# Respread the w3 weight transposes over the first pair's groups, two banks each, and move the router one group later

A Trainium2 kernel in raw Bass, reviewed for correctness before it was run.

## The reference

~~~python
import numpy as np
import jax
import jax.numpy as jnp
def _softmax(x, axis=-1):
    return jax.nn.softmax(x, axis=axis)
def _gelu(x):
    return jax.nn.gelu(x, approximate=True)
def _silu(x):
    return jax.nn.silu(x)
def _sigmoid(x):
    return jax.nn.sigmoid(x)
def _layernorm(x, axis=-1, eps=1e-05):
    m = jnp.mean(x, axis=axis, keepdims=True)
    v = jnp.var(x, axis=axis, keepdims=True)
    return (x - m) / jnp.sqrt(v + eps)
def _scatter_add(tgt, idx, src, axis=0):
    return tgt.at[idx].add(src)
def _segment_sum(src, seg, n):
    return jax.ops.segment_sum(src, seg, n)
kernel_name = 'mk_flamingo_gated_d1_seqx_r2_16b317'
def setup_inputs(seed: int=0):
    np.random.seed(seed)
    _w = jnp.asarray
    def _rec_inputs():
        import jax
        import jax.numpy as jnp
        _rk = jax.random.key(seed)
        x = -0.0003929 + 0.9999 * jax.random.normal(jax.random.fold_in(_rk, 1), (16, 256, 1024), jnp.float32)
        _lenS = 256 - jax.random.randint(jax.random.fold_in(_rk, 7), (16,), 0, max(1, 256 // 4) + 1, jnp.int32)
        _lenS2 = 256 - jax.random.randint(jax.random.fold_in(_rk, 8), (16,), 0, max(1, 256 // 4) + 1, jnp.int32)
        _ctx_1024P = jax.random.normal(jax.random.fold_in(_rk, 11), (16, 16, 512), jnp.float32)
        _ctx_1024c = jax.random.dirichlet(jax.random.fold_in(_rk, 511), 0.3 * jnp.ones((16,), jnp.float32), (16, 256))
        _ctx_1024t = jnp.einsum('bsk,bkd->bsd', _ctx_1024c, _ctx_1024P)
        _ctx_1024t = _ctx_1024t * jax.lax.rsqrt(jnp.mean(jnp.square(_ctx_1024t)) + 1e-12) * 0.953939
        ctx_1024 = 4.13588e-05 + 0.999923 * (_ctx_1024t + 0.3 * jax.random.normal(jax.random.fold_in(_rk, 611), (16, 256, 512), jnp.float32))
        _validS = jnp.arange(256)[None, :] < _lenS[:, None]
        _validS2 = jnp.arange(256)[None, :] < _lenS2[:, None]
        _causal = jnp.tril(jnp.ones((256, 256), dtype=bool))
        mask_Bx1x2048_ff1 = jnp.where(jnp.ones((16, 1, 1024), dtype=bool), 1.0, 0.0).astype(jnp.float32)
        mask_Bx1x1024_ff1 = jnp.where(jnp.ones((16, 1, 512), dtype=bool), 1.0, 0.0).astype(jnp.float32)
        _g = jax.random.normal(jax.random.fold_in(_rk, 9001), (2, 1), jnp.float32)
        _g = jnp.sign(_g) * jnp.maximum(jnp.abs(_g), 1.0) + (_g == 0) * 1.0
        g_xattn = _g[0]
        g_ffn = _g[1]
        return (x, ctx_1024, mask_Bx1x2048_ff1, mask_Bx1x1024_ff1, g_xattn, g_ffn)
    x, ctx_1024, mask_Bx1x2048_ff1, mask_Bx1x1024_ff1, g_xattn, g_ffn = _rec_inputs()
    def _L0_xattn_setup():
        import jax, jax.numpy as jnp
        import numpy as np
        B, E, COND, TX, TY, H = (16, 256, 256, 1024, 512, 8)
        D = E // H
        SCALE = float(E // H ** 0.5)
        EPS = 1e-05
        def _ws(w):
            m = w.mean(axis=1, keepdims=True)
            v = w.var(axis=1, keepdims=True)
            return (w - m) * jax.lax.rsqrt(v + EPS)
        def _conv(x, w, b, mask):
            out = jnp.einsum('oc,bct->bot', _ws(w), x) + b[None, :, None]
            return out * mask
        key = jax.random.key(seed)
        ks = jax.random.split(key, 12)
        inp = {'x': jax.random.normal(ks[0], (B, E, TX), jnp.float32), 'y': jax.random.normal(ks[1], (B, COND, TY), jnp.float32), 'mask': jnp.ones((B, 1, TX), jnp.float32), 'mask_cond': jnp.ones((B, 1, TY), jnp.float32), 'wq': jax.random.normal(ks[2], (E, COND), jnp.float32) * 0.02, 'bq': jnp.zeros((E,), jnp.float32), 'wk': jax.random.normal(ks[3], (E, COND), jnp.float32) * 0.02, 'bk': jnp.zeros((E,), jnp.float32), 'wv': jax.random.normal(ks[4], (E, E), jnp.float32) * 0.02, 'bv': jnp.zeros((E,), jnp.float32), 'wo': jax.random.normal(ks[5], (E, E), jnp.float32) * 0.02, 'bo': jnp.zeros((E,), jnp.float32), 'gamma': jnp.ones((E,), jnp.float32), 'beta': jnp.zeros((E,), jnp.float32)}
        return inp
    _L0_xattn_all = _L0_xattn_setup()
    _L0_xattn_in = {k: v for k, v in _L0_xattn_all.items() if k in ('wq', 'bq', 'wk', 'bk', 'wv', 'bv', 'wo', 'bo', 'gamma', 'beta')}
    del _L0_xattn_all
    def _L0_ffn_setup():
        import jax, jax.numpy as jnp
        import numpy as np
        TOP_K = 2
        key = jax.random.key(seed)
        ks = jax.random.split(key, 5)
        B, S, D, INTER, E = (4, 1024, 1024, 1024, 8)
        x = jax.random.normal(ks[0], (B, S, D), dtype=jnp.float32)
        w1 = jax.random.normal(ks[1], (INTER, D), dtype=jnp.float32) * (1.0 / np.sqrt(D))
        w3 = jax.random.normal(ks[2], (INTER, INTER), dtype=jnp.float32) * (1.0 / np.sqrt(INTER))
        w2 = jax.random.normal(ks[3], (D, INTER), dtype=jnp.float32) * (1.0 / np.sqrt(INTER))
        wr = jax.random.normal(ks[4], (E, D), dtype=jnp.float32) * (1.0 / np.sqrt(D))
        return {'x': x, 'w1': w1, 'w3': w3, 'w2': w2, 'wr': wr}
    _L0_ffn_all = _L0_ffn_setup()
    _L0_ffn_in = {k: v for k, v in _L0_ffn_all.items() if k in ('w1', 'w3', 'w2', 'wr')}
    del _L0_ffn_all
    return {'x': x, 'ctx_1024': ctx_1024, 'mask_Bx1x2048_ff1': mask_Bx1x2048_ff1, 'mask_Bx1x1024_ff1': mask_Bx1x1024_ff1, 'g_xattn': g_xattn, 'g_ffn': g_ffn, 'L0_xattn_wq': _L0_xattn_in['wq'], 'L0_xattn_bq': _L0_xattn_in['bq'], 'L0_xattn_wk': _L0_xattn_in['wk'], 'L0_xattn_bk': _L0_xattn_in['bk'], 'L0_xattn_wv': _L0_xattn_in['wv'], 'L0_xattn_bv': _L0_xattn_in['bv'], 'L0_xattn_wo': _L0_xattn_in['wo'], 'L0_xattn_bo': _L0_xattn_in['bo'], 'L0_xattn_gamma': _L0_xattn_in['gamma'], 'L0_xattn_beta': _L0_xattn_in['beta'], 'L0_ffn_w1': _L0_ffn_in['w1'], 'L0_ffn_w3': _L0_ffn_in['w3'], 'L0_ffn_w2': _L0_ffn_in['w2'], 'L0_ffn_wr': _L0_ffn_in['wr']}
def reference(x, ctx_1024, mask_Bx1x2048_ff1, mask_Bx1x1024_ff1, g_xattn, g_ffn, L0_xattn_wq, L0_xattn_bq, L0_xattn_wk, L0_xattn_bk, L0_xattn_wv, L0_xattn_bv, L0_xattn_wo, L0_xattn_bo, L0_xattn_gamma, L0_xattn_beta, L0_ffn_w1, L0_ffn_w3, L0_ffn_w2, L0_ffn_wr):
    import jax
    import jax.numpy as jnp
    def _L0_xattn_ref(x, y, mask, mask_cond, wq, bq, wk, bk, wv, bv, wo, bo, gamma, beta):
        import jax, jax.numpy as jnp
        import numpy as np
        B, E, COND, TX, TY, H = (16, 256, 256, 1024, 512, 8)
        D = E // H
        SCALE = float(E // H ** 0.5)
        EPS = 1e-05
        def _ws(w):
            m = w.mean(axis=1, keepdims=True)
            v = w.var(axis=1, keepdims=True)
            return (w - m) * jax.lax.rsqrt(v + EPS)
        def _conv(x, w, b, mask):
            out = jnp.einsum('oc,bct->bot', _ws(w), x) + b[None, :, None]
            return out * mask
        q = _conv(y, wq, bq, mask_cond)
        k = _conv(y, wk, bk, mask_cond)
        v = _conv(x, wv, bv, mask)
        split = lambda t: t.reshape(t.shape[0], H, D, t.shape[-1])
        q, k, v = (split(q), split(k), split(v))
        scores = jax.nn.softmax(jnp.einsum('bhdt,bhet->bhde', q, k) / SCALE, axis=-1)
        out = jnp.einsum('bhde,bhet->bhdt', scores, v)
        out = out.reshape(out.shape[0], E, -1)
        out = _conv(out, wo, bo, mask) + x
        mu = out.mean(axis=1, keepdims=True)
        var = out.var(axis=1, keepdims=True)
        out = (out - mu) * jax.lax.rsqrt(var + EPS) * gamma[None, :, None] + beta[None, :, None]
        return out * mask
    def _L0_ffn_ref(x, w1, w3, w2, wr):
        import jax, jax.numpy as jnp
        import numpy as np
        TOP_K = 2
        B, S, D = x.shape
        xr = x.reshape(-1, D)
        route_probs = jax.nn.softmax(xr @ wr.T, axis=-1)
        routes_k, indices_k = jax.lax.top_k(route_probs, TOP_K)
        gates = routes_k / jnp.sum(routes_k, axis=-1, keepdims=True)
        h = jax.nn.silu(xr @ w1.T)
        h = jax.nn.silu(h @ w3.T)
        h = h @ w2.T
        out = jnp.zeros_like(xr)
        for k in range(TOP_K):
            out = out.at[indices_k[:, k]].add(gates[:, k:k + 1] * h)
        return out.reshape(B, S, D)
    x = x + jnp.tanh(g_xattn[0]) * _L0_xattn_ref(_layernorm(x, axis=-1), ctx_1024, mask_Bx1x2048_ff1, mask_Bx1x1024_ff1, L0_xattn_wq, L0_xattn_bq, L0_xattn_wk, L0_xattn_bk, L0_xattn_wv, L0_xattn_bv, L0_xattn_wo, L0_xattn_bo, L0_xattn_gamma, L0_xattn_beta)
    x = x + jnp.tanh(g_ffn[0]) * _L0_ffn_ref(_layernorm(x, axis=-1), L0_ffn_w1, L0_ffn_w3, L0_ffn_w2, L0_ffn_wr)
    return x
_drawn_inputs = setup_inputs
def setup_inputs(seed=0):
    import zlib
    import numpy as np
    out = dict(_drawn_inputs(seed))
    spreads = {'L0_xattn_bq': (0.0, 0.8),
     'L0_xattn_bk': (0.0, 0.8),
     'L0_xattn_bv': (0.0, 0.8),
     'L0_xattn_bo': (0.0, 0.8),
     'L0_xattn_gamma': (1.0, 0.2),
     'L0_xattn_beta': (0.0, 0.399)}
    factors = {}
    for name, (base, spread) in spreads.items():
        noise = np.random.default_rng([zlib.crc32(name.encode()), seed]).standard_normal(out[name].shape)
        drawn = base * np.exp(spread * noise) if base else spread * noise
        out[name] = jnp.asarray(drawn.astype(out[name].dtype))
    for name, factor in factors.items():
        out[name] = (out[name] * factor).astype(out[name].dtype)
    return out
~~~

## The kernel before

This version passed the check below.

Parts that the change does not touch are left out, as marked.

~~~python
from contextlib import ExitStack
import concourse.bass as bass
from concourse import mybir
ALU = mybir.AluOpType
ACT = mybir.ActivationFunctionType
AX = mybir.AxisListType
F32 = mybir.dt.float32
F16 = mybir.dt.float16
I32 = mybir.dt.int32
U32 = mybir.dt.uint32
RMAX = bass.bass_isa.ReduceOp.max
P = 128
NB = 16
S = 256
T = 1024
TC = 512
HD = 32
NE = 8
CH = S // P
TT = T // P
CT = TC // P
PAIRS = NB // 2
TOK = 2 * S
FT = T // P
KT = TOK // P
GROUPS = FT + 2 * KT
STAGES = 15
EPS = 1e-5
SCORE = 1.0 / float(S // 8 ** 0.5)
XS = 1024.0
WS = 1024.0
MS = 8.0
SMALL = 16 * 15
W1_TR = range(3, 7)
W3_BANKS = {1: (2, 0), 2: (2, 0), 3: (2, 0), 4: (2, 1), 5: (2, 1), 6: (2, 0), 7: (2, 0)}
ROUTER = 7
H1S = 2.0 ** -21
H2S = 2.0 ** -26
def build(nc, a, out):
    ctx = ExitStack()
    def sb(name, shape, dt=F32):
        return ctx.enter_context(nc.sbuf_tensor(name, shape, dt))
    def sem(name):
        return ctx.enter_context(nc.semaphore(name))
    def need(eng, s, count):
        if isinstance(count, int) and count <= 0:
            return
        eng.wait_ge(s, count)
    def w3_banks(g, late):
        if g not in W3_BANKS:
            return ()
        start = 16 + sum(sum(W3_BANKS[n]) for n in W3_BANKS if n < g) + late * W3_BANKS[g][0]
        return range(start, start + W3_BANKS[g][late])
    def first_pair(j):
        return isinstance(j, int) and j == 0
    def token_stages(j):
        return (12, 14) if first_pair(j) else (13, 14)
    with ctx:
        w1b = sb("w1b", [P, FT, 2, T], F16)
        w3b = sb("w3b", [P, FT, 2, T], F16)
        w1_hi, w1_lo, w3_hi, w3_lo = w1b[:, :, 0], w1b[:, :, 1], w3b[:, :, 0], w3b[:, :, 1]
        w1f, w3f = (w[:, :, :, :].rearrange("p k a t -> p (k a t)").bitcast(F32) for w in (w1b, w3b))
        w1n, w3n = (w.rearrange("p (k f c) -> p k f c", k=FT, f=FT) for w in (w1f, w3f))
        w2t = w1f.rearrange("p (t n) -> p t n", t=FT)
        xt_hi = sb("xt_hi", [P, TT, TOK], F16)
        xt_lo = sb("xt_lo", [P, TT, TOK], F16)
        h1_hi = sb("h1_hi", [P, FT, TOK], F16)
        h1_lo = sb("h1_lo", [P, FT, TOK], F16)
        xbuf = sb("xbuf", [P, 2, 2, CH, T], F32)
        xa = [xbuf[:, 0, b] for b in range(2)]
        xs = [xbuf[:, 1, b] for b in range(2)]
        w2st = xbuf[:, :, :, :, :].rearrange("p a b c t -> p (a b c) t")
        x_hi = sb("x_hi", [P, 2, CH, T], F16)
        x_lo = sb("x_lo", [P, 2, CH, T], F16)
        ya = sb("ya", [P, CH, TC])
        y_hi = [x_hi[:, b, 0, :].rearrange("p (c t) -> p c t", c=CH) for b in range(2)]
        y_lo = [x_hi[:, b, 1, :].rearrange("p (c t) -> p c t", c=CH) for b in range(2)]
        ub = sb("ub", [P, 2, 2048])
        qk = [ub[:, b, :].rearrange("p (t n) -> p t n", t=CT) for b in range(2)]
        u = [ub[:, b, :].rearrange("p (t n) -> p t n", t=TT) for b in range(2)]
        mrow = sb("mrow", [P, T])
        mtmp = sb("mtmp", [P, TC])
        act_t = sb("act_t", [P, 2, TOK])
        h2_hi = sb("h2_hi", [P, 3, TOK], F16)
        h2_lo = sb("h2_lo", [P, 3, TOK], F16)
        sblk = sb("sblk", [P, 2, CH, P])
        t1 = sb("t1", [P, CH, S])
        m_hi = sb("m_hi", [P, 2, CH, S], F16)
        m_lo = sb("m_lo", [P, 2, CH, S], F16)
        cb = sb("cb", [P, 2, S])
        bo_b = sb("bo_b", [P, S])
        qkb_b = sb("qkb_b", [P, 2 * S])
        wqk_hi = sb("wqk_hi", [P, CH, 2 * S], F16)
        wqk_lo = sb("wqk_lo", [P, CH, 2 * S], F16)
        wo_t = sb("wo_t", [P, CH, S])
        wv_n = sb("wv_n", [P, CH, S])
        bv_b = sb("bv_b", [P, CH, P])
        wr_t = sb("wr_t", [P, FT, 2 * NE], F16)
        acc = sb("acc", [P, FT, 2 * NE])
        ident = sb("ident", [P, P])
        mtab = sb("mtab", [P, PAIRS, 56])
        mcur = sb("mcur", [P, 56])
        m1c = mcur[:, 0:16].rearrange("p (b t) -> p b t", b=2)
        m2c = mcur[:, 16:32].rearrange("p (b t) -> p b t", b=2)
# ... lines 105 to 139 left out
        bank = [ctx.enter_context(nc.psum_tensor(f"bank{n}", [P, 512], F32)) for n in range(8)]
# ... lines 141 to 146 left out
        names = """y_in mrow_in w1a_in w1b_in w3a_in w3b_in small_in
            ident_set s_zero sc_zero w_part w_max w_all w_clamp w_bits w_scale w_tr w_hi w_lo wr_tr wr_hi wr_lo
            ws_stat ws_mv ws_var ws_rstd ws_coef ws_norm ws_tr ws_copy ws_lo
            mask_tr mask_copy mask_sq tg_set gcol_set bias_set fs_part fs_set
# ... lines 151 to 185 left out
        def _(sp):
# ... lines 187 to 202 left out
            def pair(j, last=False):
                load_x(j)
                for q in (2 * j + 1,) if last else (2 * j + 1, 2 * j + 2):
                    load_y(q)
                    load_mask(q)
# ... lines 208 to 213 left out
            sp.wait_ge(sm["small_in"], SMALL)
            for w, dst in (("w1", w1n), ("w3", w3n)):
                for k in range(FT):
                    sp.dma_start(dst[:, k], a[w].rearrange("(f p) (k c) -> k p f c", p=P, c=P)[k])\
# ... lines 218 to 234 left out
        def _(pool):
# ... lines 236 to 247 left out
            def coefs(q, mvt, cot, n, eps, scale, what, used, mask=None):
                s_mv, s_var, s_rstd, s_coef = (sm[what + x] for x in ("_mv", "_var", "_rstd", "_coef"))
                pool.wait_ge(s_mv, q + 1)
                if used is not None:
                    need(pool, *used)
                pool.tensor_tensor(cot[:, 1, 0:n], mvt[:, 0:n, 0], minus[:, 0:n], ALU.mult)
# ... lines 254 to 256 left out
                if mask is None:
                    pool.tensor_tensor(cot[:, 2, 0:n], cot[:, 0, 0:n], nhalf[:, 0:n], ALU.pow).then_inc(s_rstd, 1)
                else:
                    pool.tensor_tensor(cot[:, 4, 0:n], cot[:, 0, 0:n], nhalf[:, 0:n], ALU.pow)\
                        .then_inc(sm["cn_mask"], 1)
# ... lines 262 to 277 left out
            def add_beta(q, b):
                for n in range(4):
                    c, h = n // 2, slice(TC * (n % 2), TC * (n % 2) + TC)
                    if n == 0:
# ... lines 282 to 284 left out
                        need(pool, sm["xpre_ready"], q)
                    else:
                        pool.wait_ge(sm["mtmp_step"], 7 * q + 2 * n)
                    pool.tensor_tensor(mtmp[:, :], mrow[:, h], gcol[:, 1, c:c + 1].broadcast_to([P, TC]), ALU.mult)\
                        .then_inc(sm["mtmp_step"], 1)
                    pool.wait_ge(sm["mtmp_step"], 7 * q + 2 * n + 1)
                    pool.tensor_tensor(xa[b][:, c, h], xa[b][:, c, h], mtmp[:, :], ALU.add)\
                        .then_inc(sm["mtmp_step" if n < 3 else "xpre_ready"], 1)
            def attention(j, s, context=True):
                if s in (0, 1) and context:
                    y_largest(2 * j + s, s)
                if s == 1 and first_pair(j):
                    largest(1, 0)
                if s in (3, 4) and not first_pair(j):
                    ln1(2 * j + s - 3)
                if s in (2, 4):
# ... lines 301 to 305 left out
                if s in (5, 6):
                    x_low(2 * j + s - 5, s - 5)
                if s in ((1, 2) if first_pair(j) else (7, 8)):
                    b = s - (1 if first_pair(j) else 7)
                    add_beta(2 * j + b, b)
                if s in (7, 8):
# ... lines 312 to 330 left out
        def _(pe):
            def prepare():
# ... lines 333 to 341 left out
                for n in range(3):
                    for r in range(4):
                        w, o, c = (r // 2, r % 2, n) if n < 2 else (3, r % 2, r // 2)
                        last = pe.transpose(att[n][:, P * r:P * r + P], ws[:, 2 * w + o, P * c:P * c + P], ident[:, :])
                    last.then_inc(sm["ws_tr"], 1)
                pe.wait_ge(sm["ws_copy"], 3)
                pe.wait_ge(sm["ws_lo"], 2)
            def weight(i):
                src, n = (w1n, w3n)[i // 16], i % 16
                if i == 0:
                    pe.wait_ge(sm["mask_copy"], 1)
                    pe.wait_ge(sm["wr_lo"], 1)
                if n == 0:
                    for half in "ab":
                        pe.wait_ge(sm[f"w{1 + 2 * (i // 16)}{half}_in"], 64)
                need(pe, sm["w_lo"], i - 3 if i < 16 else i - 1)
                bk = wbk[i % 4] if i < 16 else wbk[2 + i % 2]
                for r in range(4):
                    last = pe.transpose(bk[:, P * r:P * r + P], src[:, n // 2, 4 * (n % 2) + r, :], ident[:, :])
# ... lines 361 to 389 left out
            def times_value(q, b):
                pe.wait_ge(sm["t1_evac"], q + 1)
                need(pe, *((sm["sm_copy"], q + 2) if b == 0 else (sm["mt_lo"], q)))
                for c in range(CH):
                    for g in range(CH):
# ... lines 395 to 418 left out
            def attention_back(q, b, n):
                pe.wait_ge(sm["v_ready"], TT * q + 4 * (n % 2) + 4)
                if b == 1:
                    need(pe, sm["x2_ready"], 4 * q + n - 3)
                else:
                    need(pe, sm["u_ready"], TT * (q + 1) + 5 + n)
                for r in range(4):
# ... lines 426 to 428 left out
            def tokens_transposed(q, b, n):
                if n == 0:
                    pe.wait_ge(sm["xs2_ready"], q + 1)
                if b == 1:
                    need(pe, sm["xt_lo_set"], 4 * q + n - 3)
                else:
                    need(pe, sm["x2_ready"], 4 * (q + 1) + n + 1)
                for r in range(4):
# ... lines 437 to 439 left out
            def attention(j, s, d):
                b = s % 2
                if s == 0 and d in (3, 5, 6, 7):
                    project(2 * j, 0, (3, 5, 6, 7).index(d))
                elif s == 2 and d in (2, 4, 6, 7):
                    project(2 * j + 1, 1, (2, 4, 6, 7).index(d))
                elif s in (1, 3) and d == 2:
                    scores(2 * j + s // 2, s // 2)
                elif s in (3, 4) and d == 4:
                    out_times_scores(2 * j + s - 3, s - 3)
                elif (s, d) in ((4, 0), (5, 2)):
                    times_value(2 * j + s - 4, s - 4)
                elif s in (7, 8):
                    b = s - 7
                    long_product(2 * j + b, b, d)
                elif s in (10, 11) and d % 2 == 0:
                    attention_back(2 * j + b, b, d // 2)
                elif s in token_stages(j) and d % 2 == 0:
                    b = token_stages(j).index(s)
                    tokens_transposed(2 * j + b, b, d // 2)
            def ffn(j, g, d):
                if g == GROUPS:
                    j, g = j + 1, 0
                bk = fbk[g % 2]
                if d == 0 and g == 0:
                    need(pe, sm["z_used"], GROUPS * j - 1)
                if d == 0 and g >= 1:
                    need(pe, sm["z_used"], GROUPS * j + g - 1)
                if g < FT:
                    if g == 0 and d == 0:
                        pe.wait_ge(sm["xt_lo_set"], 8 * (j + 1))
                    f = slice(P * g, P * g + P)
                    parts = ((w1_hi[:, d, f], xt_hi[:, d, :]), (w1_hi[:, d, f], xt_lo[:, d, :]),
                             (w1_lo[:, d, f], xt_hi[:, d, :]))
                else:
                    if g == FT:
                        pe.wait_ge(sm["h_lo"], GROUPS * j + d + 1)
                    k, f = (g - FT) // 2, slice(TOK * (g % 2), TOK * (g % 2) + TOK)
                    tok = slice(P * k, P * k + P)
                    parts = ((h1_hi[:, d, tok], w3_hi[:, d, f]), (h1_hi[:, d, tok], w3_lo[:, d, f]),
                             (h1_lo[:, d, tok], w3_hi[:, d, f]))
                for n, (left, right) in enumerate(parts):
                    mm = pe.matmul(bk[:, :], left, right, start=d == 0 and n == 0, stop=d == FT - 1 and n == 2)
                if d == FT - 1:
                    mm.then_inc(sm["z_mm"], 1)
            def router(j):
                for k in range(KT):
                    for d in range(FT):
                        for n, x in enumerate((xt_hi, xt_lo)):
                            mm = pe.matmul(rbk[:, 16 * k:16 * k + 16], x[:, d, P * k:P * k + P], wr_t[:, d, :],
                                           start=d == 0 and n == 0, stop=d == FT - 1 and n == 1)
                mm.then_inc(sm["rt_mm"], 1)
            def gated_sum(j, g):
                pe.wait_ge(sm["h_lo"], GROUPS * j + g + 1)
                if g == FT:
                    pe.wait_ge(sm["gates_ready"], j + 1)
                    pe.wait_ge(sm["acc_ready"], j + 1)
                k = (g - FT) // 2
                for m in range(4):
                    blk = 4 * (g % 2) + m
                    for n, h in enumerate((h2_hi, h2_lo)):
                        mm = pe.matmul(abk[:, 16 * blk:16 * blk + 16], h[:, g % 3, P * m:P * m + P], gts[:, k, :],
                                       start=g == FT and m == 0 and n == 0, stop=g == GROUPS - 1 and m == 3 and n == 1,
                                       skip_group_check=True)
                mm.then_inc(sm["acc_mm"], 1)
            def value_out(n):
                k, h = n // 2, n % 2
                if n == 0:
                    pe.wait_ge(sm["w2_in"], 16)
                need(pe, sm["w2_copy"], n - 3)
                for r in range(4):
                    mm = pe.transpose(att[n % 4][:, P * r:P * r + P], w2st[:, 4 * h + r, P * k:P * k + P], ident[:, :])
                mm.then_inc(sm["w2_tr"], 1)
            def group(j, g, ja=None, w3=False):
                for d in range(FT):
                    if w3 and d % 4 == 0:
                        for i in w3_banks(g, d // 4):
                            weight(i)
                    if ja is not None:
                        attention(ja, g - 1, d)
                    ffn(j, g, d)
                if g == ROUTER:
                    if w3:
                        pe.wait_ge(sm["w_lo"], 32)
                    router(j)
                if g >= FT + 2:
                    gated_sum(j, g - 2)
                if g == 1 and not first_pair(j):
                    gated_sum(j - 1, GROUPS - 1)
            def result(ks):
                for h in range(2):
                    for k in ks:
                        mm = pe.matmul(att[h][0:NE, :], acs[:, k, :], w2t[:, k, 512 * h:512 * h + 512],
                                       start=k == 0, stop=k == FT - 1)
                    if k == FT - 1:
                        mm.then_inc(sm["fin_mm"], 1)
            prepare()
            for s in range(STAGES):
                if s in W1_TR:
                    for i in range(4):
                        weight(4 * (s - W1_TR[0]) + i)
                for d in range(FT):
                    attention(0, s, d)
            pe.wait_ge(sm["w_lo"], 16)
            group(0, 0)
            for g in range(1, GROUPS + 1):
                group(0, g, 1, w3=True)
            with pe.Fori(0, PAIRS - 2) as i:
                for g in range(1, GROUPS + 1):
                    group(i + 1, g, i + 2)
            for g in range(1, GROUPS):
                group(PAIRS - 1, g)
                if g >= FT:
                    value_out(2 * (g - FT))
                    value_out(2 * (g - FT) + 1)
            gated_sum(PAIRS - 1, GROUPS - 2)
            pe.wait_ge(sm["w2_copy"], 2 * FT)
            pe.wait_ge(sm["acs_set"], 1)
            result(range(0, FT // 2))
            gated_sum(PAIRS - 1, GROUPS - 1)
            pe.wait_ge(sm["acs_set"], 2)
            result(range(FT // 2, FT))
        @block.scalar
        def _(act):
            def normed(q, b, c_, s_coef, s_done):
                act.wait_ge(s_coef, q + 1)
                for c in range(CH):
                    ins = act.activation(xs[b][:, c, :], xa[b][:, c, :], ACT.Identity,
                                         bias=c_[:, 3, c:c + 1], scale=c_[:, 2, c:c + 1])
                ins.then_inc(s_done, 1)
            for dst, src in smalls[:8]:
                act.dma_start(dst, src).then_inc(sm["small_in"], 16)
            for b in range(2):
                normed(b, b, co, sm["ln1_coef"], sm["xs_ready"])
            act.wait_ge(sm["small_in"], SMALL)
            act.activation(tg[:, :], graw, ACT.Tanh).then_inc(sm["tg_set"], 1)
            act.wait_ge(sm["ws_coef"], 1)
            for n in range(8):
                dst = wv_n[:, n - 4, :] if n in (4, 5) else ws[:, n, :]
                act.activation(dst, wn[:, n, :], ACT.Identity, bias=coc[:, 3, n:n + 1], scale=coc[:, 2, n:n + 1])\
                    .then_inc(sm["ws_norm"], 1)
            for n in range(3):
                act.wait_ge(sm["ws_tr"], n + 1)
                if n < 2:
                    act.activation(wqk_hi[:, n, :], att[n][:, :], ACT.Copy, scale=WS).then_inc(sm["ws_copy"], 1)
                else:
                    act.activation(wo_t[:, :, :], att[n][:, :].rearrange("p (c n) -> p c n", c=CH), ACT.Copy)\
                        .then_inc(sm["ws_copy"], 1)
            act.wait_ge(sm["w_scale"], 1)
            act.wait_ge(sm["wr_tr"], 1)
            act.activation(wr_t[:, :, 0:NE], fbk[1][:, 0:FT * NE].rearrange("p (d n) -> p d n", d=FT), ACT.Copy,
                           scale=sc[:, 2, 2:3]).then_inc(sm["wr_hi"], 1)
            def weight(i):
                dst, n, k = (w1_hi, w3_hi)[i // 16], i % 16, i // 16
                if n == 0:
                    act.wait_ge(sm["w_scale"], 2 + k)
                act.wait_ge(sm["w_tr"], 2 * (i // 2) + 2)
                bk = wbk[i % 4] if i < 16 else wbk[2 + i % 2]
                act.activation(dst[:, n // 2, 512 * (n % 2):512 * (n % 2) + 512], bk[:, :], ACT.Copy,
                               scale=sc[:, k, 2:3]).then_inc(sm["w_hi"], 1)
# ... lines 600 to 610 left out
                    q = 2 * j + s // 2
                    act.wait_ge(sm["sm_sub"], q + 1)
                    act.activation(dg[:, :, :], dg[:, :, :], ACT.Exp, scale=SCORE).then_inc(sm["sm_exp"], 1)
                if s in (4, 5):
                    b, q = s - 4, 2 * j + s - 4
                    act.wait_ge(sm["mt_mm"], q + 1)
                    act.activation(m_hi[:, b], att[2][:, :].rearrange("p (c n) -> p c n", c=CH), ACT.Copy, scale=MS)\
                        .then_inc(sm["mt_hi"], 1)
                    act.wait_ge(sm["cb_mm"], q + 1)
                    act.activation(cb[:, b, :], att[3][:, 0:S], ACT.Copy, scale=XS).then_inc(sm["cb_evac"], 1)
                if s in (3, 4):
                    q = 2 * j + s - 3
                    act.wait_ge(sm["t1_mm"], q + 1)
                    act.activation(t1[:, :, :], att[3][:, :].rearrange("p (c n) -> p c n", c=CH), ACT.Copy)\
                        .then_inc(sm["t1_evac"], 1)
                if s in (8, 9):
                    b, q = s - 8, 2 * j + s - 8
                    act.wait_ge(sm["cn_coef"], q + 1)
                    for t in range(TT):
                        act.activation(u[b][:, t, :], u[b][:, t, :], ACT.Identity, bias=coc[:, 3, t:t + 1],
                                       scale=coc[:, 2, t:t + 1]).then_inc(sm["v_ready"], 1)
                if s in token_stages(j):
                    b = token_stages(j).index(s)
                    q = 2 * j + b
                    for n in range(4):
                        act.wait_ge(sm["g_mm"], 4 * q + n + 1)
                        act.activation(xt_hi[:, 2 * n:2 * n + 2, S * b:S * b + S],
                                       att[n][:, :].rearrange("p (t n) -> p t n", t=2), ACT.Copy)\
                            .then_inc(sm["xt_hi_set"], 1)
                if s in (11, 12):
                    normed(2 * j + s - 11, s - 11, co2, sm["ln2_coef"], sm["xs2_ready"])
            def attention_late(j, s):
                if s == 0:
                    y_high(2 * j + 1, 1)
                if s in (4, 5) and not first_pair(j):
                    normed(2 * j + s - 4, s - 4, co, sm["ln1_coef"], sm["xs_ready"])
            def ffn(j, g):
                first = g < FT
                act.wait_ge(sm["z_mm"], GROUPS * j + g + 1)
                act.activation(act_t[:, g % 2, :], fbk[g % 2][:, :], ACT.Tanh,
                               scale=fs[:, 0:1] if first else fs[:, 1:2]).then_inc(sm["th_ready"], 1)
                if g >= FT + 3:
                    act.wait_ge(sm["acc_mm"], 8 * j + g - FT - 2)
                act.wait_ge(sm["z_used"], GROUPS * j + g + 1)
                act.activation(h1_hi[:, g, :] if first else h2_hi[:, g % 3, :], act_t[:, g % 2, :], ACT.Copy,
                               scale=H1S if first else H2S).then_inc(sm["h_hi"], 1)
            def gates(j):
                act.wait_ge(sm["rt_gap"], j + 1)
                act.activation(gd[:, 1, :], gd[:, 0, :], ACT.Exp, scale=fs[:, 2:3]).then_inc(sm["rt_exp"], 1)
            def group(j, g, ja=None, w3=False):
                if w3:
                    for i in w3_banks(g, 0):
                        weight(i)
                if ja is not None:
                    if g == 0:
                        y_high(2 * ja, 0)
                    else:
                        attention(ja, g - 1)
                if w3:
                    for i in w3_banks(g, 1):
                        weight(i)
                if w3 and g == FT:
                    act.wait_ge(sm["fs_set"], 2)
                ffn(j, g)
                if ja is not None:
                    attention_late(ja, g - 1)
                if g == ROUTER + 1:
                    gates(j)
            y_high(0, 0)
            for s in range(STAGES):
                if s in W1_TR:
                    for i in range(4):
                        weight(4 * (s - W1_TR[0]) + i)
                attention(0, s)
                attention_late(0, s)
            act.wait_ge(sm["fs_set"], 1)
            for g in range(GROUPS):
                group(0, g, 1, w3=True)
            with act.Fori(0, PAIRS - 2) as i:
                for g in range(GROUPS):
                    group(i + 1, g, i + 2)
            for g in range(GROUPS):
                group(PAIRS - 1, g)
                if g >= FT:
                    for n in (2 * (g - FT), 2 * (g - FT) + 1):
                        act.wait_ge(sm["w2_tr"], n + 1)
                        at = slice(512 * (n % 2), 512 * (n % 2) + 512)
                        act.activation(w2t[:, n // 2, at], att[n % 4][:, :], ACT.Copy).then_inc(sm["w2_copy"], 1)
        @block.vector
        def _(dve):
            def carry():
                dve.memset(spare[:, :], 0.0)
            def y_largest(q, b):
                dve.wait_ge(sm["y_in"], 16 * (q + 1))
                dve.tensor_reduce(ysc[:, b, 0:1], ya[:, :, :], AX.XY, ALU.max, apply_absolute_value=True)\
                    .then_inc(sm["y_max"], 1)
            def y_scale(q, b):
                dve.wait_ge(sm["y_all"], q + 1)
                dve.tensor_scalar(ysc[:, b, 0:1], ysc[:, b, 1:2], 1e-30, None, ALU.max).then_inc(sm["y_clamp"], 1)
                dve.wait_ge(sm["y_clamp"], q + 1)
                si = ysc[:, b, :].bitcast(I32)
                dve.tensor_scalar(si[:, 0:1], si[:, 0:1], 0x7F800000, None, ALU.bitwise_and).then_inc(sm["y_bits"], 1)
                dve.wait_ge(sm["y_bits"], q + 1)
                dve.tensor_scalar(si[:, 2:3], si[:, 0:1], -1.0, float(268 << 23), ALU.mult, ALU.add)
                dve.tensor_scalar(si[:, 3:4], si[:, 0:1], -float(24 << 23), None, ALU.add).then_inc(sm["y_scale"], 1)
            def y_low(q, b):
                dve.wait_ge(sm["y_hi_set"], q + 1)
                dve.scalar_tensor_tensor(out=y_lo[b], in0=ya[:, :, :], scalar=ysc[:, b, 2:3], in1=y_hi[b],
                                         op0=ALU.mult, op1=ALU.subtract).then_inc(sm["y_split"], 1)
            def scale_of(n, k, src, parts):
                dve.tensor_reduce(sc[0:parts, k, 0:1], src, AX.X, ALU.max,
                                  apply_absolute_value=True).then_inc(sm["w_max"], 1)
# ... lines 723 to 775 left out
            def largest_part(k, i):
# ... lines 777 to 780 left out
                if i == 1:
                    dve.wait_ge(sm["w_part"], 2 * k + 2)
                    scale_of(1 + k, k, wmx[:, k, :], P)
                    scales(k)
            def weight(i):
                (hi, lo), n, k = ((w1_hi, w1_lo), (w3_hi, w3_lo))[i // 16], i % 16, i // 16
                at = slice(512 * (n % 2), 512 * (n % 2) + 512)
                bk = wbk[i % 4] if i < 16 else wbk[2 + i % 2]
                dve.wait_ge(sm["w_hi"], i + 1)
                dve.scalar_tensor_tensor(out=lo[:, n // 2, at], in0=bk[:, :], scalar=sc[:, k, 2:3],
                                         in1=hi[:, n // 2, at], op0=ALU.mult, op1=ALU.subtract)\
                    .then_inc(sm["w_lo"], 1)
            def scales(k):
                if k == 0:
                    dve.tensor_scalar(fs[:, 0:1], sc[:, 0, 3:4], 2.0 ** -11, None, ALU.mult)
                    dve.tensor_scalar(fs[:, 2:3], sc[:, 2, 3:4], 1.0 / XS, None, ALU.mult).then_inc(sm["fs_set"], 1)
                else:
                    dve.tensor_scalar(fs[:, 1:2], sc[:, 0, 3:4], sc[:, 1, 3:4], 2.0 ** 9, ALU.mult, ALU.mult)\
                        .then_inc(sm["fs_part"], 1)
# ... lines 800 to 867 left out
            def residual(q, b):
                dve.wait_ge(sm["xpre_ready"], q + 1)
                dve.wait_ge(*((sm["ln1_mv"], q + 2) if b == 0 else (sm["ln2_mv"], q)))
                def stats(n):
                    dve.wait_ge(sm["x2_ready"], 4 * q + n + 1)
# ... lines 873 to 893 left out
            def attention(j, s):
# ... lines 895 to 900 left out
                if s in (1, 3):
                    softmax(2 * j + s // 2, s // 2)
                if s in (3, 4) and not first_pair(j):
                    ln1(j, s - 3)
                if s in (5, 6):
# ... lines 906 to 930 left out
            def ffn(j, g):
# ... lines 932 to 934 left out
                    .then_inc(sm["z_used"], 1)
                dve.wait_ge(sm["h_hi"], GROUPS * j + g + 1)
                hi = h1_hi[:, g, :] if first else h2_hi[:, g % 3, :]
                lo = h1_lo[:, g, :] if first else h2_lo[:, g % 3, :]
                dve.scalar_tensor_tensor(out=lo, in0=buf, scalar=H1S if first else H2S, in1=hi,
                                         op0=ALU.mult, op1=ALU.subtract).then_inc(sm["h_lo"], 1)
            def top_two(j):
                dve.wait_ge(sm["rt_mm"], j + 1)
                dve.tensor_copy(lg[:, :, :], rbk[:, 0:KT * 16].rearrange("p (k n) -> p k n", k=KT))\
                    .then_inc(sm["rt_copy"], 1)
                dve.wait_ge(sm["rt_copy"], j + 1)
                dve.tensor_tensor(lgs[:, :, :], lg[:, :, 0:NE], lg[:, :, NE:2 * NE], ALU.add).then_inc(sm["rt_sum"], 1)
                dve.wait_ge(sm["rt_sum"], j + 1)
                carry()
                for k in range(KT):
                    ins = dve.max(top[:, k, :], lgs[:, k, :])
                ins.then_inc(sm["rt_max"], 1)
                dve.wait_ge(sm["rt_max"], j + 1)
                dve.tensor_tensor(gd[:, 0, :], top[:, :, 1], top[:, :, 0], ALU.subtract).then_inc(sm["rt_gap"], 1)
                for k in range(KT):
                    ins = dve.max_index(topi[:, k, :], top[:, k, :], lgs[:, k, :])
                ins.then_inc(sm["rt_idx"], 1)
                dve.wait_ge(sm["rt_idx"], j + 1)
                dve.tensor_copy(topf[:, :, :], topi[:, :, 0:2]).then_inc(sm["rt_idx2"], 1)
            def gates(j):
                dve.wait_ge(sm["rt_exp"], j + 1)
                dve.tensor_scalar(gd[:, 0, :], gd[:, 1, :], 1.0, None, ALU.add).then_inc(sm["rt_den"], 1)
                dve.wait_ge(sm["rt_den"], j + 1)
                dve.reciprocal(gd[:, 2, :], gd[:, 0, :]).then_inc(sm["rt_g1"], 1)
                dve.wait_ge(sm["rt_idx2"], j + 1)
                for n, e in enumerate((e1t, e2t)):
                    ins = dve.tensor_tensor(e[:, :, :], iot[:, :].unsqueeze(1).broadcast_to([P, KT, NE]),
                                            topf[:, :, n].unsqueeze(2).broadcast_to([P, KT, NE]), ALU.is_equal)
                ins.then_inc(sm["rt_eq"], 1)
                dve.wait_ge(sm["rt_g1"], j + 1)
                dve.tensor_tensor(gd[:, 3, :], gd[:, 1, :], gd[:, 2, :], ALU.mult).then_inc(sm["rt_g2"], 1)
                dve.wait_ge(sm["rt_eq"], j + 1)
                dve.wait_ge(sm["rt_g2"], j + 1)
                for n, e in enumerate((e1t, e2t)):
                    ins = dve.tensor_tensor(e[:, :, :], e[:, :, :], gd[:, 2 + n, :].unsqueeze(2).broadcast_to([P, KT, NE]),
                                            ALU.mult)
                ins.then_inc(sm["rt_sel"], 1)
                dve.wait_ge(sm["rt_sel"], j + 1)
                dve.tensor_tensor(e1t[:, :, :], e1t[:, :, :], e2t[:, :, :], ALU.add).then_inc(sm["rt_gate"], 1)
                dve.wait_ge(sm["rt_gate"], j + 1)
                dve.tensor_copy(gts[:, :, 0:NE], e1t[:, :, :]).then_inc(sm["gates_hi"], 1)
                dve.wait_ge(sm["gates_hi"], j + 1)
                dve.tensor_tensor(gts[:, :, NE:2 * NE], e1t[:, :, :], gts[:, :, 0:NE], ALU.subtract)\
                    .then_inc(sm["gates_ready"], 1)
            def group(j, g, ja=None, w3=False):
                if w3:
                    for i in w3_banks(g, 0):
                        weight(i)
                if ja is not None:
                    if g == 0:
                        split_y(2 * ja, 0)
                    else:
                        attention(ja, g - 1)
                if w3:
                    for i in w3_banks(g, 1):
                        weight(i)
                if g == ROUTER + 3:
                    gates(j)
                ffn(j, g)
                if g == 1 and not first_pair(j):
                    add_sums(j - 1)
                if g == 0 and ja is not None:
                    masks(ja)
                if w3 and g == 0:
                    largest_part(1, 1)
                if ja is not None and g == 1:
                    split_y(2 * ja + 1, 1)
                if g == ROUTER + 1:
                    top_two(j)
            def add_sums(j):
                dve.wait_ge(sm["acc_mm"], 8 * (j + 1))
                dve.wait_ge(sm["acc_ready"], j + 1)
                dve.tensor_tensor(acc[:, :, :], acc[:, :, :], abk[:, 0:P].rearrange("p (k n) -> p k n", k=FT),
                                  ALU.add).then_inc(sm["acc_ready"], 1)
            def last_sums(h):
                blocks = slice(4 * h, 4 * h + 4)
                dve.wait_ge(sm["acc_mm"], 8 * PAIRS - 1 + h)
                dve.wait_ge(sm["acc_ready"], PAIRS + h)
                dve.tensor_tensor(acc[:, blocks, :], acc[:, blocks, :],
                                  abk[:, 64 * h:64 * h + 64].rearrange("p (k n) -> p k n", k=4), ALU.add)\
                    .then_inc(sm["acc_ready"], 1)
                dve.wait_ge(sm["acc_ready"], PAIRS + 1 + h)
                dve.tensor_tensor(acs[:, blocks, :], acc[:, blocks, 0:NE], acc[:, blocks, NE:2 * NE], ALU.add)\
                    .then_inc(sm["acs_set"], 1)
            ln1(0, 0)
            ln1(0, 1)
            prepare()
            y_low(0, 0)
            masks(0)
            largest_part(0, 0)
            for s in range(STAGES):
                if s in W1_TR:
                    for i in range(4):
                        weight(4 * (s - W1_TR[0]) + i)
                attention(0, s)
                if s == 0:
                    split_y(1, 1)
                    largest_part(0, 1)
                if s == 12:
                    largest_part(1, 0)
            for g in range(GROUPS):
                group(0, g, 1, w3=True)
            with dve.Fori(0, PAIRS - 2) as i:
                for g in range(GROUPS):
                    group(i + 1, g, i + 2)
            for g in range(GROUPS - 1):
                group(PAIRS - 1, g)
# ... lines 1047 to 1056 left out
_INS = {"x": "x", "ctx": "ctx_1024", "mask": "mask_Bx1x2048_ff1", "mask_cond": "mask_Bx1x1024_ff1",
# ... lines 1058 to 1060 left out
        "gamma": "L0_xattn_gamma", "beta": "L0_xattn_beta",
        "w1": "L0_ffn_w1", "w3": "L0_ffn_w3", "w2": "L0_ffn_w2", "wr": "L0_ffn_wr"}
def kernel(**inputs):
    import numpy as _np
# ... lines 1065 to 1069 left out
    for short, name in _INS.items():
        v = _np.ascontiguousarray(inputs[name])
        arrays[f"in_{short}_dram"] = v
        aps[short] = nc.dram_tensor(f"in_{short}_dram", v.shape, _mybir.dt.from_np(v.dtype), kind="ExternalInput").ap()
    out = nc.dram_tensor("out_0_dram", (NB, S, T), _mybir.dt.from_np(_np.dtype("float32")), kind="ExternalOutput").ap()
    build(nc, aps, out)
    r = _run(nc, [arrays], core_ids=[0])
    return r.results[0]["out_0_dram"]
~~~

## The change

The sixteen w3 transpose banks are spread evenly, two per group over groups 1 to 8, in place of the uneven early/late table. Group 8 reads w3 row block `d` only at step `d`, so the last two banks can be prepared inside that group, with one wait for the first fourteen banks and a second before the last row block. The router product shares a PSUM bank with the transposes, so `ROUTER` moves from 7 to 8. The top-two and gate work, placed relative to `ROUTER`, moves with it.

~~~diff
--- before.py
+++ after.py
@@ -31,10 +31,9 @@
 WS = 1024.0
 MS = 8.0
 SMALL = 16 * 15
 W1_TR = range(3, 7)
-W3_BANKS = {1: (2, 0), 2: (2, 0), 3: (2, 0), 4: (2, 1), 5: (2, 1), 6: (2, 0), 7: (2, 0)}
-ROUTER = 7
+ROUTER = 8
 H1S = 2.0 ** -21
 H2S = 2.0 ** -26
 def build(nc, a, out):
     ctx = ExitStack()
@@ -45,13 +44,10 @@
     def need(eng, s, count):
         if isinstance(count, int) and count <= 0:
             return
         eng.wait_ge(s, count)
-    def w3_banks(g, late):
-        if g not in W3_BANKS:
-            return ()
-        start = 16 + sum(sum(W3_BANKS[n]) for n in W3_BANKS if n < g) + late * W3_BANKS[g][0]
-        return range(start, start + W3_BANKS[g][late])
+    def w3_banks(g):
+        return range(14 + 2 * g, 16 + 2 * g) if 1 <= g <= FT else ()
     def first_pair(j):
         return isinstance(j, int) and j == 0
     def token_stages(j):
         return (12, 14) if first_pair(j) else (13, 14)
@@ -511,17 +507,17 @@
                     mm = pe.transpose(att[n % 4][:, P * r:P * r + P], w2st[:, 4 * h + r, P * k:P * k + P], ident[:, :])
                 mm.then_inc(sm["w2_tr"], 1)
             def group(j, g, ja=None, w3=False):
                 for d in range(FT):
-                    if w3 and d % 4 == 0:
-                        for i in w3_banks(g, d // 4):
+                    if w3 and d == 0:
+                        for i in w3_banks(g):
                             weight(i)
+                    if w3 and g == FT and d in (0, FT - 1):
+                        pe.wait_ge(sm["w_lo"], 30 if d == 0 else 32)
                     if ja is not None:
                         attention(ja, g - 1, d)
                     ffn(j, g, d)
                 if g == ROUTER:
-                    if w3:
-                        pe.wait_ge(sm["w_lo"], 32)
                     router(j)
                 if g >= FT + 2:
                     gated_sum(j, g - 2)
                 if g == 1 and not first_pair(j):
@@ -658,18 +654,15 @@
                 act.wait_ge(sm["rt_gap"], j + 1)
                 act.activation(gd[:, 1, :], gd[:, 0, :], ACT.Exp, scale=fs[:, 2:3]).then_inc(sm["rt_exp"], 1)
             def group(j, g, ja=None, w3=False):
                 if w3:
-                    for i in w3_banks(g, 0):
+                    for i in w3_banks(g):
                         weight(i)
                 if ja is not None:
                     if g == 0:
                         y_high(2 * ja, 0)
                     else:
                         attention(ja, g - 1)
-                if w3:
-                    for i in w3_banks(g, 1):
-                        weight(i)
                 if w3 and g == FT:
                     act.wait_ge(sm["fs_set"], 2)
                 ffn(j, g)
                 if ja is not None:
@@ -982,18 +975,15 @@
                 dve.tensor_tensor(gts[:, :, NE:2 * NE], e1t[:, :, :], gts[:, :, 0:NE], ALU.subtract)\
                     .then_inc(sm["gates_ready"], 1)
             def group(j, g, ja=None, w3=False):
                 if w3:
-                    for i in w3_banks(g, 0):
+                    for i in w3_banks(g):
                         weight(i)
                 if ja is not None:
                     if g == 0:
                         split_y(2 * ja, 0)
                     else:
                         attention(ja, g - 1)
-                if w3:
-                    for i in w3_banks(g, 1):
-                        weight(i)
                 if g == ROUTER + 3:
                     gates(j)
                 ffn(j, g)
                 if g == 1 and not first_pair(j):
~~~

## The check

The check is the build for the chip, then a run in the instruction-level simulator with its race detector on. The run must end, and the outputs must be finite and agree with the reference within bounds. The ways it can end:

A. it passes
B. a data race: two accesses to the same memory (SBUF, PSUM or DRAM) that nothing orders, a PSUM bank conflict among them
C. a semaphore race: a wait that different increments can meet, or an increment or clear that is not ordered with a wait and can change what the wait sees
D. deadlock or hang: instructions wait on each other for ever, whether the build finds the cycle, the simulator stops, or the run times out
E. NaN or inf turns up in an output or on the way
F. wrong values: finite, but they differ from the reference by more than the check allows
G. a read of memory that was never written or still holds another tile's data, or an access out of bounds
H. the build refuses the kernel: no space, an operand or instruction that the hardware rules do not allow, or a check of the builder such as low-precision accumulation
I. the chip stops the program with an error

## The review, before the run

**W3 bank schedule.** `range(14 + 2 * g, 16 + 2 * g)` gives 16,17 at g=1 and 30,31 at g=8, so all sixteen banks appear once, in the same order on PE, ACT and DVE. Each even/odd pair now sits in one group. ACT's `2 * (i // 2) + 2` wait on `w_tr` is therefore met by the same PE group, and the in-place overwrite of a raw w3 slot still follows both of its transposes. Safe.

**w3 reads in group 8.** `w3_hi[:, d, f]` needs bank 16+2d. Steps 0 to 6 need banks up to 28, and `w_lo >= 30` covers them. Step 7 needs bank 30, and `w_lo >= 32` covers it. Meanwhile ACT and DVE write only row block 7. Safe.

**Progress of these waits.** PE `weight(30)` needs `w_lo >= 29` and `weight(31)` needs 30, both from DVE group 7's opening weights. The wait for 32 needs ACT and DVE to finish group 7 and run the opening weights of group 8. Those need nothing from PE beyond what it has already issued, and step 7 of group 8 already waits for `h_lo` of group 7. No cycle here.

**PSUM use by the router.** The bank definitions are not shown, but late transposes use `wbk[2 + i % 2]`, presumably the router and accumulator banks. `router(j)` runs after `w_lo >= 32`, and the first `gated_sum` comes two groups later. Safe.

**xt reuse.** The router reads `xt_hi` and `xt_lo` at the end of group 8. The next pair overwrites them at stages 13 and 14, which are groups 14 and 15, behind later PE transposes counted by `g_mm`. Safe.

**Gates against the gated sum.** This is the place of least trust. PE calls `gated_sum(j, g - 2)` from `g >= FT + 2`. At the end of PE group 10 it runs `gated_sum(j, 8)`, which executes `pe.wait_ge(sm["gates_ready"], j + 1)`. That consumer is tied to `FT` and did not move.

The producer is tied to the router: `if g == ROUTER + 3: gates(j)` was DVE group 10 and is now DVE group 11. Within a DVE group, `attention(ja, g - 1)` comes before `gates(j)`. Before the change the gates followed `attention(ja, 9)`. Now they follow `attention(ja, 10)`.

PE stage 10 is `attention_back(2 * j + b, b, d // 2)`, issued in PE group 11. Its PSUM results are consumed by DVE `residual`, which works on `x2_ready`. The call site of `residual` is in the omitted lines, but the surroundings point to stages 10 and 11:
- Shown consumers run in the same stage as their product: softmax at 1 and 3, `t1_evac` at 3 and 4, tokens in `token_stages`.
- ACT applies the second norm at stages 11 and 12, one stage after the statistics.
- At stage 11, PE `attention_back` with b=1 needs `x2_ready` from b=0.

With that placement, pair 0 with ja=1 goes as follows:
- PE, end of group 10, waits for `gates_ready >= 1`.
- DVE, group 11, is in `attention(1, 10)` and waits for the first `attention_back` bank of batch 2.
- That bank is a PE group 11 instruction, queued behind PE's wait.

Neither side can advance, and ACT and Pool cannot supply either count. Before the change, DVE group 10 needed PE only up to stage 9, which PE group 10 issues before its wait. The last pair has no `ja` and would be fine, but it is not reached.

**Other consumers of the move.** ACT `gates` and DVE `top_two` go to group 9 after their `ffn`, and `rt_mm` arrives at the end of PE group 8. That link is fine. `rbk` and `gts` reuse in the next pair stays behind the `gates_ready` and `acc_mm` chains.

**Numerics, shapes, space.** The arithmetic, operands and allocations are the same. Only the order changes.

The one escape is `residual` starting at stage 11 or later. DVE stage 10 would then need nothing from PE group 11.

Chances: A 8%, B 2%, C 1%, D 86%, E 0.5%, F 1%, G 0.5%, H 0.5%, I 0.5%.

Forecast: D

## The result

The version deadlocked.

~~~text
DeadlockException: Deadlock detected!
simulate(): machine quiescent with 14 timeline(s) still parked — deadlock:
  core 0 I-152: parked on SemWait { wait: SyncWait { sync_type: semaphore, id: 192, ant_name: Some("x2_ready"), wait_mode: sem_ge_reg, wait_value: None, wait_reg: Some("SP_tmp_149") }, receive_overhead_ns: 0 }
  core 0 I-1686: parked on SemWait { wait: SyncWait { sync_type: semaphore, id: 224, ant_name: Some("gates_ready"), wait_mode: sem_ge_imm, wait_value: Some(1), wait_reg: None }, receive_overhead_ns: 12 }
  core 0 I-3905: parked on SemWait { wait: SyncWait { sync_type: semaphore, id: 202, ant_name: Some("z_mm"), wait_mode: sem_ge_imm, wait_value: Some(12), wait_reg: None }, receive_overhead_ns: 8 }
  core 0 I-3907: parked on DeviceAcquire { device: Engine { engine: Activation, component: WAIT_STAGE }, role: OTHER, parts: DeviceParts { mask: 65535, mode: 0 } }
  core 0 I-399: parked on SemWait { wait: SyncWait { sync_type: semaphore, id: 194, ant_name: Some("ln2_mv"), wait_mode: sem_ge_imm, wait_value: Some(3), wait_reg: None }, receive_overhead_ns: 8 }
  core 0 I-5057: parked on SemWait { wait: SyncWait { sync_type: semaphore, id: 191, ant_name: Some("f_mm"), wait_mode: sem_ge_imm, wait_value: Some(9), wait_reg: None }, receive_overhead_ns: 7 }
  core 0 I-5059: parked on DeviceAcquire { device: Engine { engine: DVE, component: WAIT_STAGE }, role: OTHER, parts: DeviceParts { mask: 65535, mode: 0 } }
  core 0 I-5061: parked on DeviceAcquire { device: Engine { engine: DVE, component: WAIT_STAGE }, role: OTHER, parts: DeviceParts { mask: 65535, mode: 0 } }
  core 0 I-5063: parked on DeviceAcquire { device: Engine { engine: DVE, component: WAIT_STAGE }, role: OTHER, parts: DeviceParts { mask: 65535, mode: 0 } }
  core 0 I-5065: parked on DeviceAcquire { device: Engine { engine: DVE, component: WAIT_STAGE }, role: OTHER, parts: DeviceParts { mask: 65535, mode: 0 } }
  core 0 I-5067: parked on DeviceAcquire { device: Engine { engine: DVE, component: WAIT_STAGE }, role: OTHER, parts: DeviceParts { mask: 65535, mode: 0 } }
  core 0 I-5069: parked on DeviceAcquire { device: Engine { engine: DVE, component: WAIT_STAGE }, role: OTHER, parts: DeviceParts { mask: 65535, mode: 0 } }
  core 0 I-5071: parked on DeviceAcquire { device: Engine { engine: DVE, component: WAIT_STAGE }, role: OTHER, parts: DeviceParts { mask: 65535, mode: 0 } }
  core 0 I-5073: parked on DeviceAcquire { device: Engine { engine: DVE, component: WAIT_STAGE }, role: OTHER, parts: DeviceParts { mask: 65535, mode: 0 } }
  Core 0: DVE waits for PE, PE waits for DVE.
[cut]
~~~

## The repair

A later version passed the same check. Against the failing version:

~~~diff
--- before.py
+++ after.py
@@ -977,19 +977,19 @@
             def group(j, g, ja=None, w3=False):
                 if w3:
                     for i in w3_banks(g):
                         weight(i)
                 if ja is not None:
                     if g == 0:
                         split_y(2 * ja, 0)
                     else:
                         attention(ja, g - 1)
-                if g == ROUTER + 3:
+                if g == ROUTER + 2:
                     gates(j)
                 ffn(j, g)
                 if g == 1 and not first_pair(j):
                     add_sums(j - 1)
                 if g == 0 and ja is not None:
                     masks(ja)
                 if w3 and g == 0:
                     largest_part(1, 1)
                 if ja is not None and g == 1:
~~~

## Why

**Two positions in code order.** `GROUPS = FT + 2 * KT` is 16. In the first overlapped pass, j is 0 and `ja` is 1.

On PE, `group` runs `attention(ja, g - 1, d)` and `ffn(j, g, d)` for all eight steps, and only then `gated_sum(j, g - 2)` for `g >= FT + 2`. The first such call is at the end of group 10: `gated_sum(0, 8)`. There g equals `FT`, so it executes `pe.wait_ge(sm["gates_ready"], j + 1)`. PE group 11, with attention stage 10, comes later in the PE stream.

On DVE, `group` runs `attention(ja, g - 1)`, then `gates(j)` if `g == ROUTER + 3`, then `ffn(j, g)`. With `ROUTER = 8` the gates fall in group 11, after `attention(1, 10)`.

**The cycle.** PE stands at the end of group 10 and waits for `gates_ready` to reach 1. DVE raises that count only after `attention(1, 10)` in group 11. DVE is held there on `f_mm` reaching 9. Assuming four counts per batch, 9 is 4·2 + 0 + 1, the first `attention_back` bank of batch 2·1 + 0 = 2. PE issues that product in group 11 (`s in (10, 11)`), after its own wait. Neither count can come.

**The message agrees.**
- The `gates_ready` wait shows value 1.
- ACT waits for `z_mm` at 12. That is `GROUPS * j + g + 1` with g = 11, so PE finished group 10's `ffn` and did not finish group 11's.
- To get there ACT passed its `z_used` wait for g = 10. DVE raises that count in `ffn(0, 10)`, so DVE was past group 10's attention and is stuck in group 11's.
- The wait on `ln2_mv` at 3 fits Pool's `pool.wait_ge(s_mv, q + 1)` for q = 2. That is downstream of DVE.
- SP is parked on `x2_ready`, with the value in a register and not shown. The DVE timelines on `WAIT_STAGE` are queued behind.
- The last line states it: "DVE waits for PE, PE waits for DVE."

**Cause in the diff.** `ROUTER` went from 7 to 8. The gates were placed relative to it and moved from group 10 to group 11. The PE consumer was placed relative to `FT` and stayed at group 10. The old slack was one position within a group: DVE group 10 needs PE attention only up to stage 9, which PE issues before its wait.

**The repair.** It changes one line, `if g == ROUTER + 2:`, which puts the gates back in DVE group 10, after `attention(1, 9)`. Their input is early enough:
- The router runs at the end of PE group 8.
- `top_two` and ACT's `gates` run at the end of group 9 on their engines.
- `rt_exp` therefore comes from ACT code before group 10.

This breaks the cycle by moving the producer ahead of the dependent wait. It is a cure, and the later version passed the same check. The other lines of that hunk are context. The `w3_banks` schedule and the `w_lo` waits of 30 and 32 were not touched and are not part of the fault. PE had already passed both waits.

**Not settled.** The `residual` call and the lines that raise `f_mm` are left out above, so the stage-10 placement is inferred from the counts. By the code the `Fori` trips would meet the same cycle, but they were not reached. The last pair has no `ja` and would not meet it (not run).

## On a chip

Yes, the kernel would hang on a chip as well: the Trainium skill's "Debugging Trainium Hangs" page lists an unsatisfiable set of semaphore waits as a cause of hangs. The code, with the stage-10 placement inferred above, puts each missing increment behind the other engine's wait in an explicit instruction stream, so no timing frees it. No chip run is shown.

## The review in hindsight

The review was right in both the letter and the cause. The deciding step was to compare what each side of `gates_ready` is anchored to: "That consumer is tied to `FT` and did not move", while the producer follows `ROUTER + 3`. It then used the order inside the DVE group, `attention(ja, g - 1)` before `gates(j)`, to find what DVE would newly need from PE.

The weak link was the stage at which DVE starts to consume `attention_back`, since that call is in the left-out lines. The review marked this as an inference, supported it with neighbouring stages and `x2_ready`, and named the one way out. The waits on `f_mm` at 9 and `z_mm` at 12 bear the placement out. It also closed the `w3` waits of 30 and 32 correctly: PE passed them before it stopped. No real flaw shows in the argument.

## What to carry to other kernels

When a constant that places work in a software pipeline is changed, list everything placed relative to it and every consumer placed relative to something else. For each such semaphore, write down the group and the position inside the group of the wait and of the increment on both engines. Then check what the producing engine must first receive from the waiting engine. A move of one group can cross a wait even though every count still adds up.
